# A change to a kernel

A Trainium2 kernel in Tile for eight cores. Each change is traced through the code before it is run; then its result is given, and at the end why.

## The reference

~~~python
import numpy as np
import jax
import jax.numpy as jnp
def _softmax(x, axis=-1):
    return jax.nn.softmax(x, axis=axis)
def _gelu(x):
    return jax.nn.gelu(x, approximate=True)
def _silu(x):
    return jax.nn.silu(x)
def _sigmoid(x):
    return jax.nn.sigmoid(x)
def _layernorm(x, axis=-1, eps=1e-05):
    m = jnp.mean(x, axis=axis, keepdims=True)
    v = jnp.var(x, axis=axis, keepdims=True)
    return (x - m) / jnp.sqrt(v + eps)
def _scatter_add(tgt, idx, src, axis=0):
    return tgt.at[idx].add(src)
def _segment_sum(src, seg, n):
    return jax.ops.segment_sum(src, seg, n)
kernel_name = 'mk_seq_postln_d1_jaxref_r2_ef2616'
def setup_float32(seed: int=0):
    np.random.seed(seed)
    _w = jnp.asarray
    def _L0_attn_setup():
        import jax, jax.numpy as jnp
        import numpy as np
        B, N, D = (4, 2048, 512)
        H, M = (16, 128)
        DH = D // H
        def _feature_map(t, omega):
            t_omega = jnp.einsum('bhnd,dm->bhnm', t, omega)
            norm_sq = 0.5 * jnp.sum(t * t, axis=-1, keepdims=True)
            return jnp.exp(t_omega - norm_sq)
        key = jax.random.key(0)
        ks = jax.random.split(key, 6)
        x = jax.random.normal(ks[0], (B, N, D), dtype=jnp.float32)
        Wqkv = jax.random.normal(ks[1], (D, 3 * D), dtype=jnp.float32) * 0.02
        bqkv = jnp.zeros((3 * D,), dtype=jnp.float32)
        Wout = jax.random.normal(ks[2], (D, D), dtype=jnp.float32) * 0.02
        bout = jnp.zeros((D,), dtype=jnp.float32)
        omega = jax.random.normal(ks[3], (DH, M), dtype=jnp.float32)
        return {'x': x, 'Wqkv': Wqkv, 'bqkv': bqkv, 'Wout': Wout, 'bout': bout, 'omega': omega}
    _L0_attn_in = _L0_attn_setup()
    def _L0_ffn_setup():
        import jax, jax.numpy as jnp
        import numpy as np
        R = 64
        key = jax.random.key(0)
        k1, k2, k3 = jax.random.split(key, 3)
        B, S, D_IN, D_OUT = (8, 2048, 512, 512)
        x = jax.random.normal(k1, (B, S, D_IN), dtype=jnp.float32)
        weight = jax.random.normal(k2, (D_OUT, D_IN), dtype=jnp.float32) * (1.0 / np.sqrt(D_IN))
        disha = jax.random.normal(k3, (R, D_OUT), dtype=jnp.float32) * 0.01
        return {'x': x, 'weight': weight, 'disha': disha}
    _L0_ffn_in = _L0_ffn_setup()
    _d = {'L0_attn_x': _L0_attn_in['x'], 'L0_attn_Wqkv': _L0_attn_in['Wqkv'], 'L0_attn_bqkv': _L0_attn_in['bqkv'], 'L0_attn_Wout': _L0_attn_in['Wout'], 'L0_attn_bout': _L0_attn_in['bout'], 'L0_attn_omega': _L0_attn_in['omega'], 'L0_ffn_weight': _L0_ffn_in['weight'], 'L0_ffn_disha': _L0_ffn_in['disha']}
    _x0 = _d['L0_attn_x']
    _d['L0_attn_x'] = jax.random.normal(jax.random.fold_in(jax.random.key(0), 1), (8, 2048, 512), dtype=_x0.dtype)
    del _x0
    return _d
def reference_float32(L0_attn_x, L0_attn_Wqkv, L0_attn_bqkv, L0_attn_Wout, L0_attn_bout, L0_attn_omega, L0_ffn_weight, L0_ffn_disha):
    def _L0_attn_ref(x, Wqkv, bqkv, Wout, bout, omega):
        import jax, jax.numpy as jnp
        import numpy as np
        B, N, D = (4, 2048, 512)
        H, M = (16, 128)
        DH = D // H
        def _feature_map(t, omega):
            t_omega = jnp.einsum('bhnd,dm->bhnm', t, omega)
            norm_sq = 0.5 * jnp.sum(t * t, axis=-1, keepdims=True)
            return jnp.exp(t_omega - norm_sq)
        b, n, d = x.shape
        qkv = x @ Wqkv + bqkv
        q, k, v = jnp.split(qkv, 3, axis=-1)
        def to_heads(t):
            return t.reshape(b, n, H, DH).transpose(0, 2, 1, 3)
        q, k, v = (to_heads(q), to_heads(k), to_heads(v))
        q_prime = _feature_map(q, omega)
        k_prime = _feature_map(k, omega)
        k_sum = jnp.sum(k_prime, axis=2)
        denominator = jnp.einsum('bhnm,bhm->bhn', q_prime, k_sum)[..., None]
        k_v = jnp.einsum('bhnm,bhnd->bhmd', k_prime, v)
        numerator = jnp.einsum('bhnm,bhmd->bhnd', q_prime, k_v)
        out = numerator / (denominator + 1e-06)
        out = out.transpose(0, 2, 1, 3).reshape(b, n, d)
        return out @ Wout + bout
    def _L0_ffn_ref(x, weight, disha):
        import jax, jax.numpy as jnp
        import numpy as np
        R = 64
        result = jnp.einsum('bsd,od->bso', x, weight)
        r = disha.shape[0]
        pooled = x.reshape(*x.shape[:-1], x.shape[-1] // r, r).sum(axis=-2)
        return result + pooled @ disha
    x = L0_attn_x
    x = _layernorm(x + _L0_attn_ref(x, L0_attn_Wqkv, L0_attn_bqkv, L0_attn_Wout, L0_attn_bout, L0_attn_omega), axis=-1)
    x = _layernorm(x + _L0_ffn_ref(x, L0_ffn_weight, L0_ffn_disha), axis=-1)
    return x
_drawn_inputs = setup_float32
def setup_float32(seed=0):
    import zlib
    import numpy as np
    out = dict(_drawn_inputs(seed))
    spreads = {'L0_attn_bqkv': (0.0, 0.1), 'L0_attn_bout': (0.0, 0.1)}
    factors = {}
    for name, (base, spread) in spreads.items():
        noise = np.random.default_rng([zlib.crc32(name.encode()), seed]).standard_normal(out[name].shape)
        drawn = base * np.exp(spread * noise) if base else spread * noise
        out[name] = jnp.asarray(drawn.astype(out[name].dtype))
    for name, factor in factors.items():
        out[name] = (out[name] * factor).astype(out[name].dtype)
    return out
def setup_inputs():
    return {k: jnp.asarray(v).astype(jnp.bfloat16) for k, v in setup_float32(0).items()}
def reference(**inputs):
    out = reference_float32(**{k: v.astype(jnp.float32) for k, v in inputs.items()})
    return jax.tree.map(lambda v: v.astype(jnp.bfloat16), out)
~~~

## The kernel

This version passes the check below.

~~~python
import ml_dtypes
import numpy as np
import concourse.bass as bass
import concourse.tile as tile
from concourse import mybir
from concourse.libnrt import (
    PhysicalAddress,
    get_dma_mask_from_physical,
    logical_to_physical_core_id,
)
BF = mybir.dt.bfloat16
F32 = mybir.dt.float32
ACTF = mybir.ActivationFunctionType
ALU = mybir.AluOpType
ET = mybir.EngineType
N = 2048
D = 512
H = 16
M = 128
C = 512
NCH = N // C
T = 128
NT = N // T
NC2 = NT // 2
NB_T = 8
NB_KP = 5
LN_EPS = 1e-5
ATT_EPS = 1e-6
def input_shard_spec():
    return {"L0_attn_x": (("core_a", "core_b", "hbm"), None, None)}
def kernel(tc, ins, outs):
    nc = tc.nc
    x = ins["L0_attn_x"][0]
    Wqkv = ins["L0_attn_Wqkv"]
    bqkv = ins["L0_attn_bqkv"]
    Wout = ins["L0_attn_Wout"]
    bout = ins["L0_attn_bout"]
    omega = ins["L0_attn_omega"]
    ffw = ins["L0_ffn_weight"]
    disha = ins["L0_ffn_disha"]
    out = outs[0]
    mm = nc.tensor.matmul
    V, S, G = nc.vector, nc.scalar, nc.gpsimd
    with (
        tc.tile_pool(name="const", bufs=1) as cp,
        tc.tile_pool(name="work", bufs=2) as wp,
        tc.tile_pool(name="psum", bufs=1, space=bass.MemoryType.PSUM) as pp,
        tc.tile_pool(name="recv", bufs=1) as rp,
    ):
        p1cm = tc.tile_pool(name="ph1", bufs=1)
        p1 = p1cm.__enter__()
        recv = [rp.tile([128, 7, 2, D], BF, name=f"recv{c}") for c in range(NC2 - 1)]
        warm = p1.tile([128, D], BF, name="warm")
        V.memset(warm[:], 0.0)
        xT = cp.tile([128, 4, N], BF, name="xT")
        wk = p1.tile([128, 4, D], BF, name="wk")
        wv = p1.tile([128, 4, D], BF, name="wv")
        wq = cp.tile([128, 4, D], BF, name="wq")
        wo = cp.tile([128, 4, D], BF, name="wo")
        om = cp.tile([128, M], BF, name="om")
        brow = cp.tile([12, 128], BF, name="brow")
        brow2 = cp.tile([4, 128], BF, name="brow2")
        bvb = cp.tile([128, H, 32], BF, name="bvb")
        dsh2 = p1.tile([128, D], BF, name="dsh2")
        wT = p1.tile([128, 4, D], BF, name="wT")
        ident = cp.tile([128, 128], BF, name="ident")
        eye = nc.inline_tensor(np.eye(128, dtype=ml_dtypes.bfloat16), name="eye")
        wview = Wqkv.rearrange("(k p) n -> p k n", p=128)
        G.dma_start(out=brow[:], in_=bqkv.rearrange("(a p) -> a p", p=128))
        G.dma_start(out=ident[:], in_=eye[:, :])
        nc.scalar.dma_start(out=wk[:, :, 0:256], in_=wview[:, :, D : D + 256])
        for k0 in (0, 2):
            nc.sync.dma_start_transpose(
                out=xT[:, k0 : k0 + 2, 0:C], in_=x[0:C, k0 * 128 : (k0 + 2) * 128]
            )
        nc.scalar.dma_start(
            out=om[:], in_=omega[:, :].unsqueeze(0).to_broadcast([4, 32, M])
        )
        nc.scalar.dma_start(out=wk[:, :, 256:D], in_=wview[:, :, D + 256 : 2 * D])
        G.dma_start(out=brow2[:], in_=bout.rearrange("(a p) -> a p", p=128))
        nc.scalar.dma_start(out=wv[:], in_=wview[:, :, 2 * D : 3 * D])
        nc.scalar.dma_start(
            out=bvb[:].rearrange("p h d -> p (h d)"),
            in_=bqkv[2 * D : 3 * D].partition_broadcast(128),
        )
        S.preload_act_table_set("natural_log_exp_and_others")
        for t0 in range(C, N, C):
            nc.sync.dma_start_transpose(out=xT[:, :, t0 : t0 + C], in_=x[t0 : t0 + C, :])
        nc.sync.dma_start_transpose(out=wT[:], in_=ffw[:, :])
        nc.sync.dma_start(out=dsh2[0:64, :], in_=disha[:, :])
        nc.sync.dma_start(out=dsh2[64:128, :], in_=disha[:, :])
        nc.sync.dma_start(out=wq[:], in_=wview[:, :, 0:D])
        nc.sync.dma_start(out=wo[:], in_=Wout.rearrange("(k p) n -> p k n", p=128))
        neghalf = cp.tile([128, M], BF, name="neghalf")
        onesm = cp.tile([128, 128], BF, name="onesm")
        V.memset(neghalf[:], -0.5)
        V.memset(onesm[:], 1.0 / D)
        c0e = cp.tile([128, 2], F32, name="c0e")
        V.memset(c0e[:, 0:1], 0.0)
        G.memset(c0e[:, 1:2], LN_EPS)
        vaug = [p1.tile([128, 4, H, 33], BF, name=f"vaug{i}") for i in range(2)]
        for i in range(2):
            V.memset(vaug[i][:, :, :, 32:33], 1.0)
        bcol = cp.tile([128, 16], F32, name="bcol")
        kvk = cp.tile([128, H, 33], BF, name="kvk")
        w3 = cp.tile([128, 4, D], BF, name="w3")
        def psmm(name):
            return pp.tile([128, D], F32, name=name, tag="mm", bufs=2)
        ndt = pp.tile([128, 2, D], F32, name="ndt")
        order = {ET.PE, ET.Activation, ET.DVE, ET.Pool}
        cm = tc.manual_schedule(engines=order)
        cm.__enter__()
        BQ, BK, BO = 0, 4, 12
        def kproj_mm(c, g):
            ps = psmm("ps_k")
            for k in range(4):
                mm(
                    ps[:],
                    lhsT=wk[:, k, g * 128 : (g + 1) * 128],
                    rhs=xT[:, k, c * C : (c + 1) * C],
                    start=k == 0,
                    stop=k == 3,
                )
            return ps
        def kproj_ev(g, ps):
            tT = wp.tile([128, C], BF, name="kT", tag="tT", bufs=NB_T)
            tsq = wp.tile([128, C], BF, name="ksq", tag="tsq", bufs=NB_T)
            V.tensor_scalar(
                out=tT[:], in0=ps[:], scalar1=bcol[:, BK + g : BK + g + 1],
                scalar2=None, op0=ALU.add,
            )
            V.tensor_mul(tsq[:], tT[:], tT[:])
            return tT, tsq
        def kproj(c, g):
            return kproj_ev(g, kproj_mm(c, g))
        def vproj(c, t):
            ps = psmm("ps_v")
            tok = slice(c * C + t * 128, c * C + (t + 1) * 128)
            for k in range(4):
                mm(ps[:], lhsT=xT[:, k, tok], rhs=wv[:, k, :], start=k == 0, stop=k == 3)
            V.tensor_add(
                vaug[c % 2][:, t, :, 0:32],
                ps[:].rearrange("p (h d) -> p h d", d=32),
                bvb[:],
            )
        def phis():
            return [
                pp.tile([128, 2, C], F32, name=f"phi{i}", tag=f"phi{i}", bufs=1)
                for i in range(2)
            ]
        def kphi(tT, tsq):
            ph = phis()
            for t in range(4):
                tok = slice(t * 128, (t + 1) * 128)
                for p, (src, w) in enumerate(((tT, om), (tsq, neghalf))):
                    for h in range(4):
                        r = slice(32 * h, 32 * h + 32)
                        mm(
                            ph[h // 2][:, h % 2, tok],
                            lhsT=src[r, tok],
                            rhs=w[r, :],
                            start=(t == 0 and p == 0),
                            stop=(t == 3 and p == 1),
                            skip_group_check=True,
                        )
            kp = wp.tile([128, 4, C], BF, name="kp", tag="kp", bufs=NB_KP)
            for i in range(2):
                S.activation(kp[:, 2 * i : 2 * i + 2, :], ph[i][:], ACTF.Exp)
            return kp
        kvps = [
            ndt[:, i, 0:264].rearrange("p (h d) -> p h d", d=33) for i in range(2)
        ]
        kvseen = [0, 0]
        def kvacc(c, g, t, kp):
            for h in range(4):
                hd = 4 * g + h
                b = hd // 8
                kvseen[b] += 1
                mm(
                    kvps[b][:, hd % 8, :],
                    lhsT=kp[:, h, t * 128 : (t + 1) * 128],
                    rhs=vaug[c % 2][:, t, hd, :],
                    start=kvseen[b] == 1,
                    stop=kvseen[b] == 8 * 16,
                    skip_group_check=True,
                )
        def w3prep():
            w1 = p1.tile([128, 4, D], F32, name="w1")
            w1b = wT
            rm = p1.tile([128, 4], F32, name="rm")
            for k in range(4):
                G.tensor_tensor(out=w1[:, k, :], in0=wT[:, k, :], in1=dsh2[:], op=ALU.add)
                blk = w1[:, k, k * 128 : (k + 1) * 128]
                G.tensor_tensor(out=blk, in0=blk, in1=ident[:], op=ALU.add)
            yield
            for k in range(4):
                S.activation(
                    w1b[:, k, :], w1[:, k, :], ACTF.Copy, scale=1.0 / D,
                    accum_out=rm[:, k : k + 1],
                )
                if k % 2:
                    yield
            for k in range(4):
                G.tensor_scalar(
                    out=w1[:, k, :], in0=w1[:, k, :], scalar1=rm[:, k : k + 1],
                    scalar2=None, op0=ALU.subtract,
                )
                G.tensor_copy(w1b[:, k, :], w1[:, k, :])
            for _ in range(4):
                yield
            ps = psmm("ps_cm")
            for k in range(4):
                mm(ps[:], lhsT=onesm[:], rhs=w1b[:, k, :], start=k == 0, stop=k == 3)
            cmean = p1.tile([128, D], F32, name="cmean")
            V.tensor_copy(cmean[:], ps[:])
            for k in range(4):
                G.tensor_sub(w3[:, k, :], w1[:, k, :], cmean[:])
            yield
        qts, qlate = {}, []
        zst, zs, e4s, osb, attns = {}, {}, {}, {}, {}
        pend = []
        def qproj(c, g, later=False):
            ps = psmm("ps_q")
            for k in range(4):
                mm(
                    ps[:],
                    lhsT=wq[:, k, g * 128 : (g + 1) * 128],
                    rhs=xT[:, k, c * C : (c + 1) * C],
                    start=k == 0,
                    stop=k == 3,
                )
            if later:
                qlate.append((c, g, ps))
            else:
                qproj_ev(c, g, ps)
        def qproj_ev(c, g, ps):
            qsquare(*qbias(c, g, ps))
        def qbias(c, g, ps):
            tT = wp.tile([128, C], BF, name="qT", tag="tT", bufs=NB_T)
            V.tensor_scalar(
                out=tT[:], in0=ps[:], scalar1=bcol[:, BQ + g : BQ + g + 1],
                scalar2=None, op0=ALU.add,
            )
            return c, g, tT
        def qsquare(c, g, tT):
            tsq = wp.tile([128, C], BF, name="qsq", tag="tsq", bufs=NB_T)
            V.tensor_mul(tsq[:], tT[:], tT[:])
            qts[(c, g)] = (tT, tsq)
        def add_bout(c, k, eng):
            xc = xT[:, k, c * C : (c + 1) * C]
            eng.tensor_scalar(
                out=xc, in0=xc, scalar1=bcol[:, BO + k : BO + k + 1],
                scalar2=None, op0=ALU.add,
            )
        def qphi(s):
            return qphi_exp(qphi_mm(s))
        def qphi_mm(s):
            ph = phis()
            tok = slice(s % 4 * T, s % 4 * T + T)
            for p, w in enumerate((om, neghalf)):
                for g in range(4):
                    src = qts[(s // 4, g)][p]
                    for h in range(4):
                        r = slice(32 * h, 32 * h + 32)
                        mm(
                            ph[h // 2][:, h % 2, g * T : (g + 1) * T],
                            lhsT=w[r, :],
                            rhs=src[r, tok],
                            start=p == 0 and g == 0,
                            stop=p == 1 and g == 3,
                            skip_group_check=True,
                        )
            return ph
        def qphi_exp(ph):
            qp = wp.tile([128, 4, 4 * T], BF, name="qp", tag="kp", bufs=NB_KP)
            for i in range(2):
                S.activation(qp[:, 2 * i : 2 * i + 2, :], ph[i][:], ACTF.Exp)
            return qp
        def numden(qp):
            for g in range(4):
                for h in range(4):
                    lo = (4 * (g % 2) + h) * 33
                    mm(
                        ndt[:, g // 2, lo : lo + 33],
                        lhsT=qp[:, h, g * T : (g + 1) * T],
                        rhs=kvk[:, 4 * g + h, :],
                        start=True,
                        stop=True,
                        skip_group_check=True,
                    )
        def attn_mul(mid=()):
            nv = ndt[:, :, 0:264].rearrange("p i (h d) -> p i h d", d=33)
            rec = p2.tile([128, 2, 8, 1], F32, name="rec", tag="rec", bufs=2)
            at = p2.tile([128, 2, 8, 32], BF, name="at", tag="at", bufs=2)
            V.tensor_scalar(
                out=rec[:], in0=nv[:, :, :, 32:33], scalar1=ATT_EPS, scalar2=None,
                op0=ALU.add,
            )
            for a in mid:
                scale(*a)
            V.reciprocal(rec[:], rec[:])
            V.tensor_mul(at[:], nv[:, :, :, 0:32], rec[:].to_broadcast([128, 2, 8, 32]))
            return at
        def attn_tr(s, at, eng):
            attn_tr_mm(at)
            attn_cp(s, eng)
        def attn_tr_mm(at):
            for i in range(2):
                for q in range(2):
                    lo = 264 + 64 * q
                    nc.tensor.transpose(
                        ndt[:, i, lo : lo + 64].bitcast(BF),
                        at[:, i, 4 * q : 4 * q + 4, :].rearrange("p h d -> p (h d)"),
                        ident[:],
                    )
        def attn_cp(s, eng):
            attns[s] = p2.tile([128, 2, 2, T], BF, name="attn", tag="attn", bufs=2)
            src = ndt[:, :, 264:392].bitcast(BF).rearrange("p i (q n) -> p i q n", q=2)
            if eng is S:
                S.copy(attns[s][:], src)
            else:
                V.tensor_copy(attns[s][:], src)
        def wout(s):
            wout_part(s, psmm("ps_y"), 0, 4)
        def wout_part(s, ps, lo, hi):
            if lo == 0:
                zst[s] = (
                    p2.tile([128, 4, T], BF, name="zT", tag="zT", bufs=3),
                    p2.tile([128, 4, T], BF, name="zq", tag="zq", bufs=3),
                )
            for do in range(lo, hi):
                for k in range(4):
                    mm(
                        ps[:, (do - lo) * T : (do - lo + 1) * T],
                        lhsT=wo[:, k, do * 128 : (do + 1) * 128],
                        rhs=attns[s][:, k // 2, k % 2, :],
                        start=k == 0,
                        stop=k == 3,
                    )
            V.tensor_add(
                zst[s][0][:, lo:hi, :],
                ps[:, 0 : (hi - lo) * T].rearrange("p (k n) -> p k n", n=T),
                xT[:, lo:hi, s * T : (s + 1) * T],
            )
        def zsq(s, eng, lo=0, hi=4):
            z, zq = (t[:, lo:hi, :] for t in zst[s])
            if eng is S:
                S.activation(zq, z, ACTF.Square)
            else:
                eng.tensor_tensor(out=zq, in0=z, in1=z, op=ALU.mult)
        def presum(s, pairs):
            zh = p2.tile([128, 2, T], BF, name="zh", tag="zh", bufs=1)
            zf = p2.tile([128, 1, T], BF, name="zf", tag="zf", bufs=2)
            z, zq = zst[s]
            G.tensor_tensor(out=zh[:], in0=z[:, 0:2, :], in1=z[:, 2:4, :], op=ALU.add)
            G.tensor_tensor(
                out=zf[:], in0=zh[:, 0:1, :], in1=zh[:, 1:2, :], op=ALU.add
            )
            zs[s] = [zf, zq]
            if pairs:
                zs[s][1] = p2.tile([128, 2, T], BF, name="zp", tag="zp", bufs=2)
                G.tensor_tensor(
                    out=zs[s][1][:], in0=zq[:, 0:2, :], in1=zq[:, 2:4, :], op=ALU.add
                )
        def zsum(s, j, st):
            z = zs.get(s, zst[s])[j]
            kn = z.shape[1]
            for k in range(kn):
                mm(
                    st,
                    lhsT=z[:, k, :],
                    rhs=onesm[:, 0:1],
                    start=k == 0,
                    stop=k == kn - 1,
                    skip_group_check=True,
                )
        def var1(s, st):
            sts = p2.tile([128, 2], F32, name="sts", tag="sts", bufs=2)
            V.tensor_add(sts[:], st, c0e[:])
            msq = p2.tile([128, 1], F32, name="msq", tag="msq", bufs=2)
            V.scalar_tensor_tensor(
                out=msq[:], in0=sts[:, 0:1], scalar=-LN_EPS, in1=sts[:, 0:1],
                op0=ALU.mult, op1=ALU.mult,
            )
            e4s[s] = p2.tile([128, 1], F32, name="e4", tag="e4", bufs=4)
            V.scalar_tensor_tensor(
                out=e4s[s][:], in0=sts[:, 1:2], scalar=LN_EPS, in1=msq[:],
                op0=ALU.mult, op1=ALU.add,
            )
        def var1_psum(s, m, sq):
            t = p2.tile([128, 1], F32, name="t", tag="t", bufs=2)
            V.tensor_scalar(
                out=t[:], in0=m, scalar1=m, scalar2=LN_EPS, op0=ALU.mult, op1=ALU.subtract
            )
            e4s[s] = p2.tile([128, 1], F32, name="e4", tag="e4", bufs=4)
            V.tensor_scalar(
                out=e4s[s][:], in0=sq, scalar1=t[:], scalar2=LN_EPS,
                op0=ALU.subtract, op1=ALU.mult,
            )
        def ffn(s, ps=None, between=None, before=2):
            osb[s] = p2.tile([128, D], BF, name="osb", tag="osb", bufs=6)
            if ps is None:
                ps = psmm("ps_u")[:]
            for k in range(4):
                if k == before and between:
                    between()
                mm(
                    ps,
                    lhsT=zst[s][0][:, k, :],
                    rhs=w3[:, k, :],
                    start=k == 0,
                    stop=k == 3,
                )
            return ps
        def squares(s, u):
            junk = p2.tile([128, D], BF, name="junk", tag="junk", bufs=1)
            ss = p2.tile([128, 1], F32, name="ss", tag="ss", bufs=4)
            S.activation(junk[:], u, ACTF.Square, accum_out=ss[:])
            return ss
        def rstd(s, ss):
            lr = p2.tile([128, 1], F32, name="lr", tag="lr", bufs=4)
            rs = p2.tile([128, 1], F32, name="rs", tag="rs", bufs=4)
            S.activation(lr[:], ss[:], ACTF.Ln, bias=e4s[s][:], scale=1.0 / D)
            S.activation(rs[:], lr[:], ACTF.Exp, scale=-0.5)
            return rs
        def scale(s, u, rs, eng=V):
            if eng is S:
                S.activation(osb[s][:], u, ACTF.Copy, scale=rs[:])
            else:
                V.tensor_scalar(
                    out=osb[s][:], in0=u, scalar1=rs[:], scalar2=None, op0=ALU.mult
                )
            ship(s // 2, s % 2)
        steps = [(c, g) for c in range(NCH) for g in range(4)]
        prep = w3prep()
        psw = psmm("warm_up")
        for _ in range(9):
            mm(psw[:], lhsT=warm[:, 0:128], rhs=warm[:], start=True, stop=True)
        bps = ndt[:, 0, 0:8].bitcast(BF)
        nc.tensor.transpose(bps[:, 0:12], brow[:], ident[0:12, 0:12])
        V.tensor_copy(bcol[:, 0:12], bps[:, 0:12])
        ps0 = kproj_mm(0, 0)
        kts = [kproj_ev(0, ps0), kproj(0, 1)]
        nc.tensor.transpose(bps[:, 12:16], brow2[:], ident[0:4, 0:4])
        V.tensor_copy(bcol[:, 12:16], bps[:, 12:16])
        kts.append(kproj(0, 2))
        kps = {}
        todo = []
        for s, (c, g) in enumerate(steps):
            kps[s] = kphi(*kts.pop(0))
            if s + 3 < 16:
                kts.append(kproj(*steps[s + 3]))
            else:
                qproj(0, s - 13 if s < 15 else 3)
            if s == 15:
                vproj(c, g)
            for a in todo:
                kvacc(*a)
            if s + 1 < 16:
                vproj(c, g)
            todo = [(c, g, t, kps[s]) for t in range(g + 1)]
            todo += [(c, j, g, kps[s - g + j]) for j in range(g)]
            if s >= 4:
                next(prep, None)
            if s == 14:
                qproj(0, 2)
        for _ in prep:
            pass
        qps = {0: qphi(0)}
        for a in todo:
            kvacc(*a)
        for b in range(2):
            V.tensor_copy(kvk[:, 8 * b : 8 * b + 8, :], kvps[b][:])
        for k in range(4):
            add_bout(0, k, G)
        qproj(1, 0, later=True)
        p1cm.__exit__(None, None, None)
        p2cm = tc.tile_pool(name="ph2", bufs=2, reuse_waits="tile")
        p2 = p2cm.__enter__()
        recv.append(p2.tile([128, 7, 2, D], BF, name="recv_last", bufs=1))
        coll = tc.collective(
            replica_groups=[list(range(8))],
            shared_outs=[r[:] for r in recv],
            sems=4 * NC2,
        )
        cc = coll.__enter__()
        entered = []
        def ship(c, t):
            near, far = cc.sems[4 * c + 2 * t], cc.sems[4 * c + 2 * t + 1]
            tok = (2 * c + t) * T
            rows = out[:, tok : tok + 128, :].rearrange("b p d -> p b d")
            for arm in tc.SwitchCoreId([ET.Pool, ET.SP], n=256):
                base = arm.logical - arm.logical % 8
                node = arm.node_id_4 & 1
                r = arm.logical % 8
                def phys(lg):
                    return logical_to_physical_core_id(lg, node, trn_type="TRN2")
                root = phys(base)
                masks = [
                    get_dma_mask_from_physical(phys(base + i), root) for i in range(1, 8)
                ]
                if r == 0:
                    if not entered:
                        cc.wait_entry_barrier(synchronizes=[recv[0][:]])
                    G.dma_start(out=rows[:, 0, :], in_=osb[2 * c + t][:])
                    for sem, lo, hi in ((near, 0, 3), (far, 3, 7)):
                        cc.wait_inc(
                            sem,
                            sum(bin(m).count("1") for m in masks[lo:hi]),
                            acquire=[recv[c][:, lo:hi, t, :]],
                        )
                        nc.sync.dma_start(
                            out=rows[:, 1 + lo : 1 + hi, :], in_=recv[c][:, lo:hi, t, :]
                        )
                else:
                    pa = PhysicalAddress.from_phys(root, node_id=arm.node_id_4)
                    cc.remote_dma(
                        recv[c][:, r - 1, t, :],
                        osb[2 * c + t][:],
                        remote_sem=near if r < 4 else far,
                        pid=pa.pnc,
                        routing_id=pa.rid,
                        dma_engine_mask=masks[r - 1],
                    )
            entered.append(1)
        qplan = {
            0: (1, 1), 1: (1, 3), 2: (2, 0), 3: (2, 1), 4: (2, 2), 5: (2, 3),
            6: (3, 0), 7: (3, 1), 8: (3, 2), 9: (3, 3),
        }
        bplan = {}
        for c, s0 in ((1, 2), (2, 6)):
            bplan[s0] = [(c, 0, V)]
            bplan[s0 + 1] = [(c, 1, V), (c, 3, V)]
            bplan[s0 + 2] = [(c, 2, V)]
        for k in range(4):
            bplan[9 + k] = [(3, k, G)]
        st = ndt[:, 0, 392:394]
        late = []
        for s in range(NT - 2):
            heavy = s in qplan
            numden(qps.pop(s))
            at = attn_mul(() if heavy else late)
            qs = [qbias(*a) for a in qlate]
            qlate.clear()
            if heavy:
                for a in late:
                    scale(*a)
            late = []
            qps[s + 1] = qphi(s + 1)
            f, w = s - 2, s - 1
            if s == 0:
                qproj(*qplan[0])
            if f >= 0:
                ps = ffn(f)
                V.tensor_copy(osb[f][:], ps)
            if heavy:
                for a in qs:
                    qsquare(*a)
            if s == 1:
                wout(w)
            attn_tr_mm(at)
            if f >= 0:
                for j in range(2):
                    zsum(f, j, st[:, j : j + 1])
            attn_cp(s, S if heavy else V)
            if s == 0:
                qproj(1, 2, later=True)
            if f >= 0:
                var1(f, st)
                late = [(f, osb[f][:], rstd(f, squares(f, osb[f][:])))]
            if not heavy:
                for a in qs:
                    qsquare(*a)
            if s > 1:
                if s < NT - 3:
                    wout(w)
                else:
                    for i in range(2):
                        wout_part(w, psmm("ps_y"), 2 * i, 2 * i + 2)
            if s > 0 and heavy:
                qproj(*qplan[s], later=True)
            if w >= 0:
                if s < NT - 3:
                    zsq(w, S)
                    presum(w, heavy)
                else:
                    for i in range(2):
                        zsq(w, G, 2 * i, 2 * i + 2)
            for a in bplan.get(s, ()):
                add_bout(*a)
        a, b, d, e = range(NT - 4, NT)
        qp = qphi(e)
        numden(qps.pop(d))
        scale(*late.pop())
        at = attn_mul()
        ua = ffn(a)
        pw = psmm("ps_y")
        for j in range(2):
            zsum(a, j, pw[:, 256 + j : 257 + j])
        attn_tr_mm(at)
        ss = squares(a, ua)
        var1(a, pw[:, 256:258])
        attn_cp(d, V)
        scale(a, ua, rstd(a, ss), S)
        pa, pb = phis()
        wout_part(b, pw, 0, 2)
        wout_part(b, pa[:, 0, :], 2, 4)
        zsq(b, S)
        numden(qp)
        at = attn_mul()
        ub = ffn(b, pb[:, 0, :], lambda: zsum(b, 0, pw[:, 256:257]), 3)
        zsum(b, 1, pw[:, 257:258])
        ss = squares(b, ub)
        var1_psum(b, pw[:, 256:257], pw[:, 257:258])
        scale(b, ub, rstd(b, ss), S)
        for i in range(2):
            wout_part(d, psmm("ps_y"), 2 * i, 2 * i + 2)
        attn_tr_mm(at)
        attn_cp(e, V)
        zsq(d, V)
        ud = ffn(d, pa[:, 0, :], lambda: zsum(d, 0, pb[:, 1, 0:1]))
        zsum(d, 1, pb[:, 1, 1:2])
        ss = squares(d, ud)
        var1_psum(d, pb[:, 1, 0:1], pb[:, 1, 1:2])
        scale(d, ud, rstd(d, ss), S)
        for i in range(2):
            wout_part(e, psmm("ps_y"), 2 * i, 2 * i + 2)
        zsq(e, V)
        ue = ffn(e, pb[:, 0, :], lambda: zsum(e, 0, st[:, 0:1]))
        zsum(e, 1, pa[:, 1, 0:1])
        ss = squares(e, ue)
        var1_psum(e, st[:, 0:1], pa[:, 1, 0:1])
        scale(e, ue, rstd(e, ss))
        coll.__exit__(None, None, None)
        cm.__exit__(None, None, None)
        p2cm.__exit__(None, None, None)
~~~

## The check

Each version is built for the chip and then run in the instruction-level simulator with its race detector on. The run must end, and the outputs must be finite and agree with the reference within bounds. A version can fail by a data race, a semaphore race, a deadlock, NaN or inf, wrong values, a read of memory that it has not written, or a refusal by the build. The simulator fills memory that was never written with NaN and refuses most reads of bytes that still belong to an earlier tile. Tile gives a tile its slot at its first write; tiles of one tag take their slots in the order in which the code first writes them, while other ready work may be reordered; a deadlock over slots is found when the kernel is built. The race detector takes semaphore waits and drains, with what follows from them, as order. Queue order serves between TensorE's matmuls and transposes, except in the row-tile case below; on another engine it does not order a compute instruction's write after an earlier compute instruction's read, whatever the distance. It also counts as data races, when nothing orders them, two engines on one PSUM bank and 32-partition quadrant, reads included; two matmuls from different row tiles of one tiling mode into one bank and quadrant; and two Pool instructions in which different Q7 cores both read or both write the same 16 partitions, the cores being counted from each operand's start partition. A wait on an engine's compute instruction covers its earlier compute instructions. Most reads of SBUF or PSUM bytes last written under another tensor's name are refused, padding included.

## Change 1, to the kernel above

~~~diff
--- before.py
+++ after.py
@@ -539,10 +539,17 @@
         for s in range(NT - 2):
             heavy = s in qplan
             numden(qps.pop(s))
-            at = attn_mul(() if heavy else late)
-            qs = [qbias(*a) for a in qlate]
+            after = heavy or qlate
+            if heavy:
+                at = attn_mul()
+                qs = [qbias(*a) for a in qlate]
+            else:
+                qs = [qbias(*a) for a in qlate]
+                at = attn_mul(() if after else late)
+                for a in qs:
+                    qsquare(*a)
             qlate.clear()
-            if heavy:
+            if after:
                 for a in late:
                     scale(*a)
             late = []
@@ -568,9 +575,6 @@
             if f >= 0:
                 var1(f, st)
                 late = [(f, osb[f][:], rstd(f, squares(f, osb[f][:])))]
-            if not heavy:
-                for a in qs:
-                    qsquare(*a)
             if s > 1:
                 if s < NT - 3:
                     wout(w)
@@ -613,18 +617,18 @@
         ss = squares(b, ub)
         var1_psum(b, pw[:, 256:257], pw[:, 257:258])
         scale(b, ub, rstd(b, ss), S)
-        for i in range(2):
-            wout_part(d, psmm("ps_y"), 2 * i, 2 * i + 2)
+        wout_part(d, psmm("ps_y"), 0, 2)
+        wout_part(d, pa[:, 1, :], 2, 4)
         attn_tr_mm(at)
         attn_cp(e, V)
         zsq(d, V)
-        ud = ffn(d, pa[:, 0, :], lambda: zsum(d, 0, pb[:, 1, 0:1]))
+        ud = ffn(d, None, lambda: zsum(d, 0, pb[:, 1, 0:1]))
         zsum(d, 1, pb[:, 1, 1:2])
         ss = squares(d, ud)
         var1_psum(d, pb[:, 1, 0:1], pb[:, 1, 1:2])
         scale(d, ud, rstd(d, ss), S)
-        for i in range(2):
-            wout_part(e, psmm("ps_y"), 2 * i, 2 * i + 2)
+        wout_part(e, psmm("ps_y"), 0, 2)
+        wout_part(e, pa[:, 0, :], 2, 4)
         zsq(e, V)
         ue = ffn(e, pb[:, 0, :], lambda: zsum(e, 0, st[:, 0:1]))
         zsum(e, 1, pa[:, 1, 0:1])
~~~

### Trace

1. Hunks in diff order.
   - Hunk 1 (top of the main loop): adds `after = heavy or qlate`. It splits the order into a heavy arm (`attn_mul()` then `qbias`) and a light arm (`qbias`, `attn_mul(() if after else late)`, `qsquare`). It replaces `if heavy:` by `if after:` around the scaling loop, which comes after `qlate.clear()`. It touches tags tT, tsq, rec, at, the lists `qlate` and `late`, and through `scale` the calls of `ship`.
   - Hunk 2: removes the later `qsquare` loop of light trips.
   - Hunk 3 (tail): `wout_part(d)` uses one mm slot and `pa[:, 1, :]`. `ffn(d)` moves from `pa[:, 0, :]` to a new mm tile. `wout_part(e)` uses one mm slot and `pa[:, 0, :]`.

2. Hunk 1, heavy trips. `qplan` has keys 0 to 9. At s=0, `heavy` is True, so `after` is True. The issue order is `attn_mul()` with an empty `mid`, then `qbias` on qlate, which holds `(1, 0, ps)` from before the loop. Then `qlate.clear()`, then `if after:` with True, and `late` is empty. At s=5, `late` holds the entry for f=2, made at s=4, and it is scaled after the biases. This matches the old order, and `qsquare` still follows `if heavy:` lower down. Nothing changes for s=0..9.

3. Hunk 1, trip s=10, the first light one. What is in `qlate`? At s=9 the line `if s > 0 and heavy: qproj(*qplan[s], later=True)` appended `(3, 3, ps)`. At s=10 the length is therefore 1.
   - `after = heavy or qlate` evaluates `False or qlate`. Python's `or` returns the second operand itself, so `after` is the same list object as `qlate`, not a boolean.
   - `qs = [qbias(*a) for a in qlate]` builds one entry.
   - `attn_mul(() if after else late)`: the list has one element, so `()` is passed and `mid` scales nothing.
   - `qlate.clear()` empties that object in place, and with it `after`.
   - `if after:` now tests an empty list and is false. The loop `for a in late: scale(*a)` is skipped.
   - `late = []` then discards the entries.

4. What did `late` hold at s=10? At s=9, f=7 and `late = [(f, osb[f][:], rstd(f, squares(f, osb[f][:])))]`, so it held the tuple for tile 7. Is tile 7 scaled elsewhere? The tail calls `scale(*late.pop())` for f=11, then a=12, b=13, d=14, e=15. Trips s=11, 12 and 13 scale f=8, 9 and 10. No line scales tile 7.

5. Consequence. `scale` ends with `ship(s // 2, s % 2)`, so `ship(3, 1)` is never built. That call alone holds `G.dma_start(out=rows[:, 0, :], ...)` and the sync DMAs for `tok = (2*3+1)*128 = 896`. Rows 896..1023 of `out` in all eight batches get no writer. `rows` slices are disjoint for every other (c, t), so no other call covers them.

6. Can the missing ship hang or be refused? Its semaphores are `cc.sems[14]` and `cc.sems[15]`. Both the `remote_dma` that increments them and the `wait_inc` that waits on them are in the same missing call, on all cores, so no wait is left unmatched. `recv[3][:, :, 1, :]` is neither written nor read. The entry barrier runs at the first ship, c=0. Whether the exit of `tc.collective` checks for unused semaphores is not in the printed lines. The `rs` of tile 7 is written and unread, which only frees its slot.

7. Trips s=11..13. `qlate` is empty, since `qproj(..., later=True)` needs heavy. `after` is the empty list, so `attn_mul(late)` scales through `mid`, and the later `if after:` is false. One scale each, as before.

8. Does the earlier `qsquare` at s=10 close a slot cycle? The new qT and qsq tiles belong to (3,3). With NB_T = 8, the eight previous tiles of each tag end with (3,2), and the slot wanted is that of (1,3). Its last reader is `qphi(7)`, issued at s=6. The PE needs nothing from DVE at s=10 for that. The `ps_q` bank is read by `qbias` before `attn_mul` touches ndt. `qphi(12)` at s=11 is the first to read `qts[(3, 3)]`. No cycle, and the removal in hunk 2 leaves no square undone.

9. Hunk 3, banks. PSUM holds mm (2), phi0 (2), phi1 (2) and ndt (2), eight in all. `ua` is on one mm slot and `pw` on the other.
   - `psmm("ps_y")` for d takes the slot of `ua`, after the ScalarE scale of a. The second half goes to `pa[:, 1, 0:256]`, first written there by a matmul with `start=True`, before the `tensor_add` reads it.
   - `ffn(d, None, ...)` takes a tile in the slot of `pw`, whose last readers are the two instructions of `var1_psum(b)`, already issued on VectorE. Its four matmuls are one group in their own bank, and the `between` column goes to `pb[:, 1, 0:1]`, another bank.
   - `wout_part(e)` takes the mm slot of d's first half, freed by its `tensor_add`, and `pa[:, 0, :]`, last read by b's `tensor_add`.
   - `ue` sits in `pb[:, 0, :]`, after ScalarE's reads of `ub`.
   - `zsum(e, 1, pa[:, 1, 0:1])` writes the bank that d's second `tensor_add` read. The dependence is on the same tensor's bank, so it is tracked.

   Each group starts after the earlier group of its bank is closed, so no live partial sum loses its `has_written` bits. The Trainium skill's PSUM page says such a clear touches bits and not data, which also protects column 0 of `pb[:, 1, :]` when column 1 starts.

10. Operands. `V.tensor_add` in `wout_part` takes one PSUM input and one SBUF input. `ud` is read by ScalarE only. All are legal.

11. Weighing. Hunks 2 and 3 show no fault. The aliasing of `after` and `qlate` drops tile 7 on every schedule. No wait is orphaned, so the run is expected to end, with 128 rows per batch of `out` never written. Unwritten memory holds NaN in the simulator, so the finiteness check on the output should be what trips. Less likely labels are wrong values, should output storage start otherwise, or a complaint about never-written memory.

Verdict before the run: it produces NaN or inf (chance of passing: 3 in 100).

### Result

The version gave wrong values.

~~~text
AssertionError: relative error 2.500305e-01 > 2e-2
assert 0.25003053239522866 < 0.02
~~~

## Trying a fix

Trace steps 3 to 5 found this fault: `qlate.clear()` empties the list that `after` names, so `scale` for tile 7 is skipped. The message's 2.500305e-01 against 2e-2 fits 128 of 2048 rows unwritten: a norm ratio of sqrt(1/16) = 0.25 if they read as zero, likely, since no NaN was reported.

~~~diff
--- before.py
+++ after.py
@@ -540,5 +540,5 @@
             heavy = s in qplan
             numden(qps.pop(s))
-            after = heavy or qlate
+            after = heavy or bool(qlate)
             if heavy:
                 at = attn_mul()
~~~

`bool(qlate)` is taken before the clear, so trip 10 passes `()` to `attn_mul` and then scales tile 7 once, after the square of (3, 3). Trips 11 to 13 get False and scale inside `attn_mul`; heavy trips stay as they were. All sixteen calls of `ship` return. The earlier run got past the build and the race detector with the new tail banks; the only added work is the tile 7 scale and its ship, whose osb slot, one of six, is reused by tile 13 in the tail. Chance of passing: 94 in 100.

The patched version passed the check.

The pass confirms that fixing the flag before `qlate.clear()` restores tile 7; the patched version was not run on a chip. The patch cures the fault, adds no order, and keeps all three hunks. Moving `qlate.clear()` below the scaling loop would also do. That the missing rows read as zeros remains an inference, and the reordering and the tail's new banks were tested only together.

## Why change 1 failed

The deciding rule is Python's: `or` returns its second operand itself when the first is false, and clearing a list in place changes what every name for it tests as. It comes from the code and the language, not from the chip or the scheduler.

Before the change, the flag was `heavy`, a boolean that no clear can alter. A trip with `heavy` false passed `late` to `attn_mul` whatever `qlate` held. A chip would be harmed too (not run): no instruction writes those output rows.

The trace in hindsight. Steps 3 to 5 found the real cause. Step 11 went wrong in choosing the label: "Unwritten memory holds NaN in the simulator, so the finiteness check on the output should be what trips." It carried the check's general line on never-written memory over to the output buffer, although no printed line speaks of `out` itself. The finite error shows that `out` held no NaN when it was compared.

The trace had what it needed to weigh the other label. Step 5 had named the missing rows, with all others right, and a finite start of zeros turns that share into a plain wrong-values failure, which step 11 itself listed as less likely. No line reads the missing rows back, so what they held could show only in the comparison itself.

Semaphores 14 and 15 in step 6, the slot of (1,3) at s=10 in step 8, and f=8, 9, 10 at s=11, 12, 13 in step 4 agree with the code. Step 9's finding of no fault agrees with the pass of the patched version, which keeps those tail lines unchanged.

To carry over. When a flag is built with `or` from a list that is cleared before the flag's second test, run the trip where only the list is true. For an output block that nothing writes, do not assume NaN: work out the error that a zero start would give as well.
